# Parallel rotary attention and block-quantised SiLU feed-forward over normalised tokens

A Trainium2 kernel in raw Bass, and a series of changes to it. Each change is traced through the code, then its result is given.

The kernel runs four parts in turn: `weights_part` quantises and transposes the feed-forward weights and splits the weights into high and low halves, `ffn_part` normalises the tokens and runs the gated feed-forward, `attention_part` runs rotary attention, and `output_part` projects and adds the stored rest. Each engine has its own instruction stream inside a block, and counted semaphores order the streams. In `attention_part` a step handles one batch and one pair of heads in 16 slots; each slot scores a query tile, applies the exponent, transposes `prob` in two groups through `t_ps`, and multiplies by the values. The same slots also prepare the next step: `PROJECT` slots write a projection into `a_ps`, and `TURN` slots transpose the rotated queries and keys from `yrot` into `a_ps`, from which the scalar and vector engines take the high and low parts. `v_low` and `qk_low` count the drained projections and turns, and the tensor engine waits on them before it writes `a_ps` again.

## The inputs

The reference program's inputs, by name, type and shape:

~~~text
L0_attn_queries: float32 [4, 1024, 256]
L0_attn_Wq: float32 [256, 1024]
L0_attn_Wkv: float32 [256, 2048]
L0_attn_Wout: float32 [1024, 256]
L0_attn_bout: float32 [256]
L0_ffn_w_gate: float32 [704, 256]
L0_ffn_w_up: float32 [704, 256]
L0_ffn_w_down: float32 [256, 704]
~~~

## The kernel

This version passes the check below. Parts that the changes do not touch are left out, as marked.

~~~python
from contextlib import ExitStack
import numpy as np
import concourse.bass as bass
from concourse import mybir
F32 = mybir.dt.float32
F32R = mybir.dt.float32r
I32 = mybir.dt.int32
ALU = mybir.AluOpType
ACT = mybir.ActivationFunctionType
AX = mybir.AxisListType
P = 128
BATCH, SEQ, D = 4, 1024, 256
HEADS, DH, ROT = 16, 64, 32
INNER = HEADS * DH
FF = 704
BLOCK16 = 16
TOK = BATCH * SEQ
TILES = TOK // P
DC = D // P
FT = -(-FF // P)
FPAD = FT * P
FH = FF // 2
PAIRS = INNER // P
STEPS = BATCH * PAIRS
QT = SEQ // P
WP = 3 * P
GRP = 4
GCOL = GRP * P
SCALE = DH ** -0.5
EPS = 1e-5
EXPONENT = 0x7F800000
ROUND_AT = 1.5 * 2.0 ** 22
TIE_DOWN = 1.0 + 2.0 ** -21
HI, LO = 0, 1
PARTS = ((HI, HI), (LO, HI), (HI, LO))
class Chain:
    def __init__(self, eng, sem):
        self.eng, self.sem, self.base, self.n = eng, sem, 0, 0
    def turn(self, base):
        self.base, self.n = base, 0
    def mark(self, ins):
        ins.then_inc(self.sem, 1)
        self.n += 1
    def wait(self):
        self.eng.wait_ge(self.sem, self.base + self.n)
    def link(self, ins, beside=None):
        self.mark(ins)
        if beside:
            beside()
        self.wait()
def blocks(ap):
    return ap.rearrange("p (n c) -> p n c", c=BLOCK16)
def spread(ap):
    return ap.unsqueeze(2).to_broadcast([P, ap.shape[1], BLOCK16])
def scale_steps(v, src, tmp):
    nb = src.shape[1] // BLOCK16
    amax, scale, inv = (a[:, 0:nb] for a in tmp[0:3])
    return [
        lambda: v.tensor_reduce(amax, blocks(src), axis=AX.X, op=ALU.max, apply_absolute_value=True),
        lambda: v.tensor_scalar(scale, amax, 1.0 / 6.0, 1e-12, ALU.mult, ALU.max),
        lambda: v.tensor_scalar(inv, scale, TIE_DOWN, None, ALU.mult),
        lambda: v.reciprocal(inv, inv),
    ]
def block_scales(nc, chain, src, tmp, beside=()):
    for k, step in enumerate(scale_steps(nc.vector, src, tmp)):
        chain.link(step(), beside[k] if k < len(beside) else None)
# ... lines 67 to 78 left out
def round_blocks(nc, chain, src, dst, tmp, beside=()):
    *steps, last = round_steps(nc.vector, nc.vector, src, dst, tmp)
    for k, step in enumerate(steps):
        chain.link(step(), beside[k] if k < len(beside) else None)
    return last()
SCALE_OPS = 4
ROUND_OPS = 5
X_OPS = SCALE_OPS + 2
QUANT_OPS = SCALE_OPS + ROUND_OPS
def weights_part(nc, sb, psum, sem, io, kept):
# ... lines 89 to 113 left out
    def outputs(n, kind, w, c):
        src = ps[n % 2]
        if kind == "gu":
            yield src[:, 0:FF], [wgT[:, h, c, w, :] for h in (HI, LO)]
        else:
            k = min(4, FT - c)
            yield src[:, 0:k * D], [wdT[:, h, c * D:(c + k) * D] for h in (HI, LO)]
    with nc.Block() as block:
        @block.sync
        def _(sp):
            full = FF // P
            for w, name in enumerate(("w_gate", "w_up")):
                rows = w_in[:, w, :].rearrange("p (t k) -> p t k", k=D)
                sp.dma_start(rows[:, 0:full, :],
                             io[name][0:full * P, :].rearrange("(t p) k -> p t k", p=P)).then_inc(w_ff_in[w], 16)
                sp.dma_start(rows[0:FF - full * P, full, :], io[name][full * P:FF, :]).then_inc(w_ff_in[w], 16)
            sp.dma_start(wd_in[:, :].rearrange("p (o k) -> p o k", o=DC)[:, :, 0:FF],
                         io["w_down"].rearrange("(o p) k -> p o k", p=P)).then_inc(w_ff_in[2], 16)
# ... lines 132 to 139 left out
            for pr in range(PAIRS):
                u = pr % 2
                if pr >= 2:
                    sp.wait_ge(wp_low, pr - 1)
                sp.dma_start(wp_in[:, u, :], io["w_pairs"][pr]).then_inc(wp_loaded[u], 16)
                if pr >= 1:
                    sp.wait_ge(wp_low, pr)
                    sp.dma_start(io["wp_scratch"][pr - 1], wp_hl[:, 1 - u, :, :].bitcast(F32)).then_inc(wp_stored[1 - u], 16)
            sp.wait_ge(wp_low, PAIRS)
            sp.dma_start(io["wp_scratch"][PAIRS - 1], wp_hl[:, 1, :, :].bitcast(F32)).then_inc(wp_stored[1], 16)
            for u in range(2):
                sp.wait_ge(wp_stored[u], 16 * PAIRS // 2)
            sp.wait_ge(tables_in, 48)
        @block.gpsimd
        def _(pool):
            used, full = FF % P, FF // P
            nc.gpsimd.memset(w_in[used:P, :, full * D:FT * D], 0.0).then_inc(pads, 1)
            pool.wait_ge(pads, 1)
            nc.gpsimd.memset(wd_in[:, :].rearrange("p (o k) -> p o k", o=DC)[:, :, FF:FPAD], 0.0).then_inc(pads, 1)
            for pr in range(PAIRS):
                u = pr % 2
                pool.wait_ge(wp_high, pr + 1)
                nc.gpsimd.tensor_tensor(wp_hl[:, u, LO, :], wp_in[:, u, :], wp_hl[:, u, HI, :].bitcast(F32),
                                        ALU.subtract).then_inc(wp_low, 1)
# ... lines 164 to 166 left out
        def _(dve):
            chain = Chain(dve, chain_s)
            def low_parts(n):
                dve.wait_ge(high_out, n + 1)
                for src, dst in outputs(n, *units[n]):
                    last = nc.vector.tensor_tensor(dst[LO], src, dst[HI].bitcast(F32), ALU.subtract)
                last.then_inc(low_out, 1)
            def statistics(k):
                if k == 0:
                    dve.wait_ge(x_in, 16)
                for t in range(GRP * k, GRP * (k + 1)):
                    nc.vector.bn_stats(stats[:, t, :], x_all[:, t * D:(t + 1) * D]).then_inc(stats_done, 1)
# ... lines 179 to 199 left out
            chain.link(v.tensor_tensor(total, even, odd, ALU.add))
            chain.link(v.tensor_scalar(mean[:, :], total, 0.5, None, ALU.mult))
            chain.link(v.tensor_tensor(diff, even, odd, ALU.subtract))
            chain.link(v.tensor_tensor(spread, stats[:, :, 2], stats[:, :, 5], ALU.add))
            chain.link(v.scalar_tensor_tensor(out=diff, in0=diff, scalar=0.25, in1=diff, op0=ALU.mult, op1=ALU.mult))
            chain.link(v.scalar_tensor_tensor(out=var, in0=spread, scalar=1.0 / D, in1=diff, op0=ALU.mult, op1=ALU.add))
            v.tensor_scalar(var, var, EPS, None, ALU.add).then_inc(var_ready, 1)
            dve.wait_ge(sd_ready, 1)
            chain.link(v.reciprocal(root, root))
            chain.link(v.tensor_tensor(total, root, root, ALU.mult))
            chain.link(v.scalar_tensor_tensor(out=total, in0=total, scalar=-0.5, in1=var, op0=ALU.mult, op1=ALU.mult))
            chain.link(v.scalar_tensor_tensor(out=rstd[:, :], in0=total, scalar=1.5, in1=root, op0=ALU.add, op1=ALU.mult))
            for n in range(4, len(units)):
                low_parts(n)
        @block.scalar
        def _(act):
            def high_parts(n):
                act.wait_ge(turned, n + 1)
                for src, dst in outputs(n, *units[n]):
                    last = nc.scalar.activation(dst[HI], src, ACT.Copy)
                last.then_inc(high_out, 1)
            def high_pair(pr):
                u = pr % 2
                act.wait_ge(wp_loaded[u], 16 * (pr // 2 + 1))
                if pr >= 2:
                    act.wait_ge(wp_stored[u], 16 * (pr // 2))
                nc.scalar.activation(wp_hl[:, u, HI, :], wp_in[:, u, :], ACT.Copy).then_inc(wp_high, 1)
            for pairs, tiles in (((0, 1), (0, 1)), ((2, 3), (2, 3)), ((4, 5, 6, 7), ())):
                for pr in pairs:
                    high_pair(pr)
                for n in tiles:
                    high_parts(n)
            act.wait_ge(wo_loaded, 16)
            nc.scalar.activation(wo[:, HI, :], wo_in[:, :], ACT.Copy).then_inc(wo_high, 1)
            for n in range(4, len(units)):
                high_parts(n)
            act.wait_ge(var_ready, 1)
            nc.scalar.activation(ln[4][:, :], ln[3][:, :], ACT.Sqrt).then_inc(sd_ready, 1)
        @block.tensor
        def _(pe):
            pe.wait_ge(tables_in, 48)
            for n, (kind, w, c) in enumerate(units):
                pe.wait_ge(quantised, w + 1 if kind == "gu" else 3)
                if n >= 2:
                    pe.wait_ge(low_out, n - 1)
                dst = ps[n % 2]
                if kind == "gu":
                    for t in range(FT):
                        last = nc.tensor.transpose(dst[:, t * P:(t + 1) * P],
                                                   wq8[:, w, t * D + c * P:t * D + (c + 1) * P], ident[:, :])
                else:
                    for j in range(c, min(c + 4, FT)):
                        for o in range(DC):
                            at = (j - c) * D + o * P
                            last = nc.tensor.transpose(dst[:, at:at + P],
                                                       wd8[:, o * FPAD + j * P:o * FPAD + (j + 1) * P], ident[:, :])
                last.then_inc(turned, 1)
def ffn_part(nc, sb, psum, sem, io, kept):
    NG = TILES // GRP
    xn = sb("xn", [P, 2, GRP * D], F32)
    xq = sb("xq", [P, 2, GRP * D], F32)
    tmp = tuple(sb(f"f_{name}", [P, GRP * D // n], F32)
                for name, n in (("amax", BLOCK16), ("scale", BLOCK16), ("inv", BLOCK16), ("y", 1), ("m", 1)))
    xtmp = tuple(sb(f"x_{name}", [P, GRP * D // n], F32)
                 for name, n in (("amax", BLOCK16), ("scale", BLOCK16), ("inv", BLOCK16), ("y", 1), ("m", 1)))
    xnT = sb("xnT", [P, GRP, 2, DC, P], F32R)
    xqT = sb("xqT", [P, GRP, 2, DC, P], F32R)
    sg = sb("sg", [P, FF], F32)
    h = sb("h", [P, FF], F32)
    hq = sb("hq", [P, FPAD], F32)
    hT = sb("hT", [P, 2, FT, P], F32R)
    xb = sb("xb", [P, 2, GRP * D], F32)
    res = sb("res", [P, 2, D], F32)
    turn = psum("turn", [P, 2 * 512], F32)
    x_ps = psum("x_ps", [P, 512], F32)
    gate_ps = psum("gate_ps", [P, 2, 512], F32)
    up_ps = psum("up_ps", [P, 2, 512], F32)
    down_ps = psum("down_ps", [P, 512], F32)
    chain_s, pool_chain = sem("f_chain"), sem("f_pool_chain")
    pad_zero, first_ready = sem("pad_zero"), sem("first_ready")
    x_normed, x_steps, y_ready, group_ready = sem("x_normed"), sem("x_steps"), sem("y_ready"), sem("group_ready")
    x_turned, x_high, x_low = sem("x_turned"), sem("x_high"), sem("x_low")
    xn_stored = sem("xn_stored")
    bias_added = sem("bias_added")
    gate_up, silu_done, h_done, hq_ready = sem("gate_up"), sem("silu_done"), sem("h_done"), sem("hq_ready")
    h_turned, h_high, h_low, down_done = sem("h_turned"), sem("h_high"), sem("h_low"), sem("down_done")
    res_ready, res_stored = sem("res_ready"), [sem(f"res_stored{i}") for i in range(2)]
    x_all, mean, rstd, ident = kept["x_all"], kept["mean"], kept["rstd"], kept["ident"]
    wgT, wdT = kept["wgT"], kept["wdT"]
    def groups(eng, group):
        group(0, 0)
        group(1, 1)
        with eng.Fori(1, NG // 2 - 1) as n:
            group(n * 2, 0)
            group(n * 2 + 1, 1)
        group(NG - 2, 0)
        group(NG - 1, 1)
    def ahead(g, k):
        return type(g) is not int or g + k < NG
    def x_parts(t):
        for to, c0 in ((xnT, 0), (xqT, 2 * P)):
            yield to[:, t], x_ps[:, c0:c0 + 2 * P].rearrange("p (c n) -> p c n", c=DC)
    with nc.Block() as block:
        @block.vector
        def _(dve):
# ... lines 305 to 327 left out
            def low_x(n, t, i):
                if i == 0:
                    dve.wait_ge(x_high, n + 1)
                to, src = list(x_parts(t))[i]
                ins = nc.vector.tensor_tensor(to[:, LO], src, to[:, HI].bitcast(F32), ALU.subtract)
                if i == 1:
                    ins.then_inc(x_low, 1)
            def low_h(n):
                dve.wait_ge(h_high, n + 1)
                nc.vector.tensor_tensor(hT[:, LO, :, :], turn[:, 0:FPAD].rearrange("p (c n) -> p c n", c=FT),
                                        hT[:, HI, :, :].bitcast(F32), ALU.subtract).then_inc(h_low, 1)
            def add_rest(g, u, t):
                dve.wait_ge(down_done, g * GRP + t + 1)
                dve.wait_ge(bias_added, g + 1)
                if not (type(g) is int and g * GRP + t < 2):
                    dve.wait_ge(res_stored[t % 2], 16 * (g * 2 + t // 2))
                nc.vector.tensor_tensor(res[:, t % 2, :], down_ps[:, 0:D], xb[:, u, t * D:(t + 1) * D],
                                        ALU.add).then_inc(res_ready, 1)
            def group(g, u):
                chain.turn(first_ops + g * GRP * QUANT_OPS)
                for t in range(GRP):
# ... lines 349 to 366 left out
                    round_blocks(nc, chain, h[:, :], hq[:, 0:FF], tmp,
                                 [None] * 3 + x_low_steps).then_inc(hq_ready, 1)
                    if t:
                        add_rest(g, u, t - 1)
                    elif not (type(g) is int and g == 0):
                        add_rest(g - 1, 1 - u, GRP - 1)
            nc.vector.memset(hq[:, FF:FPAD], 0.0).then_inc(pad_zero, 1)
            for t in range(GRP):
                chain.mark(normalise(0, 0, t))
# ... lines 376 to 390 left out
        def _(pool):
            chain = Chain(pool, pool_chain)
            def prepare(g, u):
                chain.turn((g - 1) * 2)
                scaled, _, _, added, rounded, last = round_steps(nc.gpsimd, nc.vector, xn[:, u, :], xq[:, u, :], xtmp)
                pool.wait_ge(x_steps, X_OPS * (g - 1) + SCALE_OPS)
                scaled().then_inc(y_ready, 1)
                pool.wait_ge(x_steps, X_OPS * g)
                chain.link(added())
                chain.link(rounded())
                last().then_inc(group_ready, 1)
            def bias(g, u):
                nc.gpsimd.tensor_tensor(xb[:, u, :], x_all[:, bass.ds(g * GRP * D, GRP * D)], kept["bout"][:, :],
                                        ALU.add).then_inc(bias_added, 1)
            def group(g, u):
                if ahead(g, 1) and not (type(g) is int and g == 0):
                    pool.wait_ge(res_ready, g * GRP)
                if ahead(g, 2):
                    prepare(g + 2, u)
                if ahead(g, 1):
                    bias(g + 1, 1 - u)
            prepare(1, 1)
            bias(0, 0)
            groups(pool, group)
        @block.scalar
        def _(act):
            def high_x(n, t):
                act.wait_ge(x_turned, n + 1)
                if t == 0 and not (type(n) is int and n == 0):
                    act.wait_ge(xn_stored, 4 * n)
                for to, src in x_parts(t):
                    ins = nc.scalar.activation(to[:, HI], src, ACT.Copy)
                ins.then_inc(x_high, 1)
            def silu(n):
                act.wait_ge(gate_up, n + 1)
                if not (type(n) is int and n == 0):
                    act.wait_ge(h_done, n)
                nc.scalar.activation(sg[:, :].rearrange("p (a n) -> p a n", a=2), gate_ps[:, :, 0:FH],
                                     ACT.Silu).then_inc(silu_done, 1)
            def group(g, u):
                for t in range(GRP):
                    n = g * GRP + t
                    if t + 1 < GRP or ahead(g, 1):
                        silu(n + 1)
                    if ahead(g, 1):
                        high_x(n + GRP, t)
                    act.wait_ge(h_turned, n + 1)
                    if not (type(n) is int and n == 0):
                        act.wait_ge(down_done, n)
                    nc.scalar.activation(hT[:, HI, :, :], turn[:, 0:FPAD].rearrange("p (c n) -> p c n", c=FT),
                                         ACT.Copy).then_inc(h_high, 1)
            for t in range(GRP):
                high_x(t, t)
            silu(0)
            groups(act, group)
        @block.tensor
        def _(pe):
            def turn_x(n, u, t):
                if not (type(n) is int and n == 0):
                    pe.wait_ge(x_low, n)
                for i, src in enumerate((xn, xq)):
                    for c in range(DC):
                        ins = nc.tensor.transpose(x_ps[:, (DC * i + c) * P:(DC * i + c + 1) * P],
                                                  src[:, u, t * D + c * P:t * D + (c + 1) * P], ident[:, :])
                ins.then_inc(x_turned, 1)
            def gate_and_up(n, t):
                pe.wait_ge(x_low, n + 1)
                for w, ps in enumerate((gate_ps, up_ps)):
                    if not (type(n) is int and n == 0):
                        pe.wait_ge(h_done if w else silu_done, n)
                    for a in range(2):
                        k = 0
# ... lines 463 to 469 left out
            def down(n):
# ... lines 471 to 474 left out
                for hs, ws in PARTS:
                    for j in range(FT):
                        ins = nc.tensor.matmul(down_ps[:, 0:D], hT[:, hs, j, :], wdT[:, ws, j * D:(j + 1) * D],
                                               start=k == 0, stop=k == 3 * FT - 1)
                        k += 1
                ins.then_inc(down_done, 1)
            def group(g, u):
                for t in range(GRP):
# ... lines 483 to 492 left out
                    for j in range(FT):
                        ins = nc.tensor.transpose(turn[:, j * P:(j + 1) * P], hq[:, j * P:(j + 1) * P], ident[:, :])
                    ins.then_inc(h_turned, 1)
            pe.wait_ge(pad_zero, 1)
            pe.wait_ge(first_ready, 1)
# ... lines 498 to 504 left out
            def store_x(g):
                sp.wait_ge(x_low, (g + 1) * GRP)
                sp.dma_start(io["xn_scratch"][bass.ds(g * GRP, GRP)].rearrange("t p n -> p t n"),
                             xnT[:, :, :, :, :].rearrange("p t h c n -> p t (h c n)").bitcast(F32)).then_inc(xn_stored, 16)
            def group(g, more):
                for t in range(GRP):
                    n = g * GRP + t
                    if more and t == GRP - 1:
                        store_x(g + 1)
                    sp.wait_ge(res_ready, n + 1)
                    sp.dma_start(io["part_scratch"][bass.ds(n, 1)].rearrange("t p n -> p (t n)"),
                                 res[:, t % 2, :]).then_inc(res_stored[t % 2], 16)
# ... lines 517 to 523 left out
def attention_part(nc, sb, psum, sem, io, kept):
# ... lines 525 to 544 left out
    o_ps = psum("o_ps", [P, 512], F32)
    a_ps = psum("a_ps", [P, 512], F32)
    x_loaded = [sem(f"x_loaded{t}") for t in range(QT)]
    w_loaded = [sem(f"w_loaded{i}") for i in range(2)]
    scored, max_done, exp_done = sem("scored"), sem("max_done"), sem("exp_done")
    turned, high_out, low_out = sem("p_turned"), sem("p_high_out"), sem("p_low_out")
    pv_done, low_moved, o_added, normed = sem("pv_done"), sem("low_moved"), sem("o_added"), sem("normed")
    inv_done, inv_stored = sem("inv_done"), sem("inv_stored")
    inv_spread = [sem(f"inv_spread{i}") for i in range(2)]
    o_stored = [sem(f"o_stored{i}") for i in range(2)]
    projected, products, rotated, passed = sem("projected"), sem("products"), sem("rotated"), sem("passed")
    v_high, v_low = sem("v_high"), sem("v_low")
    qk_turned, qk_high, qk_low = sem("qk_turned"), sem("qk_high"), sem("qk_low")
    PROJECT = {slot: t for t, slot in enumerate((0, 1, 3, 5, 7, 9, 10, 11))}
    TURN = {slot: t for t, slot in enumerate((2, 4, 6, 8, 10, 11, 12, 13))}
    LAST_TURN = max(TURN)
    assert LAST_TURN < 2 * QT - 2
    def turn_at(i, last):
        if i not in TURN or last:
            return None
        return 0 if i == LAST_TURN else 1 if i in PROJECT else 2
    def so_far(slots, i):
        return sum(slot <= i for slot in slots)
    def group_of(first, gg, back):
        return not first or gg >= back
    def steps(eng, half_step):
        half_step(0, 0, True, False)
        half_step(1, 1, False, False)
        with eng.Fori(1, STEPS // 2 - 1) as n:
            half_step(n * 2, 0, False, False)
            half_step(n * 2 + 1, 1, False, False)
        half_step(STEPS - 2, 0, False, False)
        half_step(STEPS - 1, 1, False, True)
    def q_view(ap):
        return ap[:, 0:2 * P].rearrange("p (c n) -> p c n", c=2)
    def k_view(ap):
        return ap[:, 2 * P:4 * P].rearrange("p (c n) -> p c n", c=2)
    with nc.Block() as block:
        @block.tensor
        def _(pe):
            def project(s, a, t):
                pe.wait_ge(x_loaded[t], 16 * (s + 1))
                pe.wait_ge(w_loaded[a], 8 * (s - a) + 16)
                if not (type(s) is int and s == 0 and t == 0):
                    pe.wait_ge(v_low, s * QT + t)
                k = 0
# ... lines 591 to 595 left out
                ins.then_inc(projected, 1)
            def turn(s, t, bank):
                pe.wait_ge(rotated, s * QT + t + 1)
                pe.wait_ge(passed, s * QT + t + 1)
                for c in range(4):
                    ins = nc.tensor.transpose(bank[:, c * P:(c + 1) * P],
                                              yrot[:, t % 2, c, :, :].rearrange("p k d -> p (k d)"), ident[:, :])
                ins.then_inc(qk_turned, 1)
            def turn_beside(s, t, projections):
                pe.wait_ge(v_low, s * QT + projections)
                pe.wait_ge(qk_low, s * QT + t)
                turn(s, t, a_ps)
            def scores(a, i, at):
                for half in range(2):
                    for n, k in enumerate((k_hi[a], k_lo[a])):
                        ins = nc.tensor.matmul(s_ps[at % 2][:, half, :], q_hl[a][:, i // QT, (i % QT) * P:(i % QT + 1) * P],
                                               k[:, i // QT, half * 512:(half + 1) * 512], start=n == 0, stop=n == 1)
                ins.then_inc(scored, 1)
            def values(first_step, s, gg, j, va, head, buf):
# ... lines 615 to 618 left out
                for kt in (2 * j, 2 * j + 1):
                    for part in (HI, LO):
                        ins = nc.tensor.matmul(o_ps[:, :], v_hl[va][:, kt, head, :, :].rearrange("p h d -> p (h d)"),
                                               pT[buf][:, part, kt, :], start=kt == 0 and part == HI,
                                               stop=kt == QT - 1 and part == LO)
                ins.then_inc(pv_done, 1)
            def half_step(s, a, first, last):
                for i in range(2 * QT):
                    pe.wait_ge(exp_done, 16 * s + i + 1)
                    if i < 2 * QT - 2:
                        scores(a, i + 2, i)
                    elif not last:
                        if i == 2 * QT - 2:
                            pe.wait_ge(qk_low, (s + 2) * QT)
                        scores(1 - a, i + 2 - 2 * QT, i)
                    for half in range(3):
                        if half == turn_at(i, last):
                            turn_beside(s + 1, TURN[i], so_far(PROJECT, i - 1))
                        if half == 2:
                            break
                        if not (first and i == 0):
                            pe.wait_ge(low_out, 32 * s + 2 * (i - 1) + half + 1)
                        for k in range(4):
                            kt = 4 * half + k
                            ins = nc.tensor.transpose(t_ps[half][:, k * P:(k + 1) * P],
                                                      prob[i % 2][:, kt * P:(kt + 1) * P], ident[:, :])
                        ins.then_inc(turned, 1)
                    gg, j = divmod(i, GRP)
                    if group_of(first, gg, 1):
                        va, head = (a, (gg - 1) // 2) if gg else (1 - a, 1)
                        values(first, s, gg, j, va, head, (gg + 1) % 2)
                    if i in PROJECT and not last:
                        pe.wait_ge(qk_low, (s + 1) * QT + so_far(TURN, i))
                        project(s + 1, 1 - a, PROJECT[i])
            project(0, 0, 0)
            for t in range(QT):
                if t + 1 < QT:
                    project(0, 0, t + 1)
                if t >= 2:
                    pe.wait_ge(qk_low, t - 1)
                turn(0, t, t_ps[t % 2])
            pe.wait_ge(qk_low, QT)
            scores(0, 0, 0)
# ... lines 662 to 666 left out
        def _(act):
            def split_v(s, a, t, first):
                act.wait_ge(projected, s * QT + t + 1)
                plain = a_ps[:, 0:4 * DH].rearrange("p (c k n) -> p c k n", c=4, k=1)[:, :, :, ROT:DH]
                nc.scalar.activation(yrot[:, t % 2, :, :, ROT:DH], plain.to_broadcast([P, 4, 2, DH - ROT]),
                                     ACT.Copy).then_inc(passed, 1)
                if not first:
                    act.wait_ge(pv_done, 16 * (s - 1) + t // 2 - 3)
                nc.scalar.activation(v_hl[a][:, t, :, HI, :], a_ps[:, 2 * P:3 * P].rearrange("p (c n) -> p c n", c=2),
                                     ACT.Copy).then_inc(v_high, 1)
            def split_qk(s, a, t, bank):
                act.wait_ge(qk_turned, s * QT + t + 1)
                nc.scalar.activation(q_hl[a][:, :, t * P:(t + 1) * P], q_view(bank), ACT.Copy, scale=SCALE)
                nc.scalar.activation(k_hi[a][:, :, t * P:(t + 1) * P], k_view(bank), ACT.Copy).then_inc(qk_high, 1)
            def exponent(n, i):
                act.wait_ge(max_done, n)
                nc.scalar.activation(prob[i % 2][:, :], s_ps[i % 2][:, :, :].rearrange("p a n -> p (a n)"), ACT.Exp,
                                     bias=neg_max[:, i % 2:i % 2 + 1],
                                     accum_out=sums[:, i % 8:i % 8 + 1]).then_inc(exp_done, 1)
            def move_low(groups):
                act.wait_ge(pv_done, groups * GRP)
                nc.scalar.activation(lowsum[:, :], o_ps[DH:P, :], ACT.Copy).then_inc(low_moved, 1)
            def half_step(s, a, first, last):
                for i in range(2 * QT):
                    gg, j = divmod(i, GRP)
                    if j == 0 and group_of(first, gg, 2):
                        move_low(4 * s + gg - 1)
                    if not (last and i == 2 * QT - 1):
                        exponent(16 * s + i + 2, i + 1)
                    for half in range(3):
                        if half == turn_at(i, last):
                            split_qk(s + 1, 1 - a, TURN[i], a_ps)
                        if half == 2:
                            break
                        act.wait_ge(turned, 32 * s + 2 * i + half + 1)
                        nc.scalar.activation(pT[gg % 2][:, HI, 4 * half:4 * half + 4, j * P:(j + 1) * P],
                                             t_ps[half][:, :].rearrange("p (k n) -> p k n", k=4),
                                             ACT.Copy).then_inc(high_out, 1)
                    if i in PROJECT and not last:
                        split_v(s + 1, 1 - a, PROJECT[i], first)
            split_v(0, 0, 0, True)
            for t in range(QT):
                if t + 1 < QT:
                    split_v(0, 0, t + 1, True)
                split_qk(0, 0, t, t_ps[t % 2])
            exponent(1, 0)
            steps(act, half_step)
            move_low(4 * STEPS - 1)
            move_low(4 * STEPS)
        @block.vector
        def _(dve):
            def rotate(s, a, t):
                dve.wait_ge(v_high, s * QT + t + 1)
                cs = rope[:, t * 2 * ROT:(t + 1) * 2 * ROT].rearrange("p (k c n) -> p k c n", k=1, c=2)
                src = a_ps[:, 0:4 * DH].rearrange("p (c k n) -> p c k n", c=4, k=1)
                nc.vector.tensor_tensor(ab[:, t % 2, :, :, :], src[:, :, :, 0:ROT].to_broadcast([P, 4, 2, ROT]),
                                        cs.to_broadcast([P, 4, 2, ROT]), ALU.mult).then_inc(products, 1)
                nc.vector.tensor_tensor(v_hl[a][:, t, :, LO, :], a_ps[:, 2 * P:3 * P].rearrange("p (c n) -> p c n", c=2),
                                        v_hl[a][:, t, :, HI, :].bitcast(F32), ALU.subtract).then_inc(v_low, 1)
            def split_qk(s, a, t, bank):
                dve.wait_ge(qk_high, s * QT + t + 1)
                q = q_hl[a][DH:P, :, t * P:(t + 1) * P]
                nc.vector.scalar_tensor_tensor(out=q, in0=q_view(bank)[DH:P], scalar=SCALE, in1=q.bitcast(F32),
                                               op0=ALU.mult, op1=ALU.subtract)
                nc.vector.tensor_tensor(k_lo[a][:, :, t * P:(t + 1) * P], k_view(bank),
                                        k_hi[a][:, :, t * P:(t + 1) * P].bitcast(F32), ALU.subtract).then_inc(qk_low, 1)
            def maximum(n, i):
                dve.wait_ge(scored, n)
                nc.vector.tensor_reduce(neg_max[:, i % 2:i % 2 + 1], s_ps[i % 2][:, :, :], axis=AX.XY, op=ALU.max,
                                        negate=True).then_inc(max_done, 1)
            def add_low(groups, head, buf, free):
                dve.wait_ge(low_moved, groups)
                if free:
                    dve.wait_ge(normed, groups - 2)
                nc.vector.tensor_tensor(o_raw[head * DH:(head + 1) * DH, buf, :], o_ps[0:DH, :], lowsum[:, :],
                                        ALU.add).then_inc(o_added, 1)
            def invert(groups, buf, free):
                dve.wait_ge(exp_done, GRP * groups)
                if free:
                    dve.wait_ge(normed, groups - 2)
                nc.vector.reciprocal(inv_sum[:, buf * GRP:(buf + 1) * GRP],
                                     sums[:, buf * GRP:(buf + 1) * GRP]).then_inc(inv_done, 1)
            def half_step(s, a, first, last):
                for i in range(2 * QT):
                    gg, j = divmod(i, GRP)
                    if j == 0:
                        if group_of(first, gg, 2):
                            add_low(4 * s + gg - 1, (gg // 2 + 1) % 2, gg % 2, group_of(first, gg, 4))
                        if group_of(first, gg, 1):
                            invert(4 * s + gg, (gg + 1) % 2, group_of(first, gg, 3))
                    if not (last and i >= 2 * QT - 2):
                        maximum(16 * s + i + 3, i)
                    if turn_at(i, last) in (0, 1):
                        split_qk(s + 1, 1 - a, TURN[i], a_ps)
                    for half in range(2):
                        dve.wait_ge(high_out, 32 * s + 2 * i + half + 1)
                        to = pT[gg % 2][:, :, 4 * half:4 * half + 4, j * P:(j + 1) * P]
                        nc.vector.tensor_tensor(to[:, LO], t_ps[half][:, :].rearrange("p (k n) -> p k n", k=4),
                                                to[:, HI].bitcast(F32), ALU.subtract).then_inc(low_out, 1)
                    if turn_at(i, last) == 2:
                        split_qk(s + 1, 1 - a, TURN[i], a_ps)
                    if i in PROJECT and not last:
                        rotate(s + 1, 1 - a, PROJECT[i])
            rotate(0, 0, 0)
            for t in range(QT):
                if t + 1 < QT:
                    rotate(0, 0, t + 1)
                split_qk(0, 0, t, t_ps[t % 2])
            maximum(1, 0)
            maximum(2, 1)
            steps(dve, half_step)
            add_low(4 * STEPS - 1, 1, 0, True)
            invert(4 * STEPS, 1, True)
            add_low(4 * STEPS, 1, 1, True)
        @block.gpsimd
        def _(pool):
            def add_products(s, t):
                pool.wait_ge(products, s * QT + t + 1)
                pairs = ab[:, t % 2, :, :, :].rearrange("p c k (j e) -> p c k j e", e=2)
                out = yrot[:, t % 2, :, :, 0:ROT].rearrange("p c k (j e) -> p c k j e", e=2)
                for e in range(2):
                    cos, sin = pairs[:, :, 0:1, :, e], pairs[:, :, 1:2, :, 1 - e]
                    twice = [P, 4, 2, ROT // 2]
                    ins = nc.gpsimd.tensor_tensor(out[:, :, :, :, e], cos.to_broadcast(twice), sin.to_broadcast(twice), ALU.add)
                ins.then_inc(rotated, 1)
                pool.wait_ge(rotated, s * QT + t + 1)
            def normalise(groups, head, buf, loads, free):
# ... lines 794 to 800 left out
                pool.wait_ge(normed, groups)
            def half_step(s, a, first, last):
                for i in range(2 * QT):
                    gg, j = divmod(i, GRP)
                    if j == 0 and group_of(first, gg, 2):
                        normalise(4 * s + gg - 1, (gg // 2 + 1) % 2, gg % 2, 2 * s + gg // 2, group_of(first, gg, 4))
                    if i in PROJECT and not last:
                        add_products(s + 1, PROJECT[i])
# ... lines 809 to 815 left out
            def load_w(at, a):
                sp.dma_start(w[a][:, :, :, :].rearrange("p h c n -> p (h c n)").bitcast(F32),
                             io["wp_scratch"][bass.ds(at, 1)].rearrange("t p h n -> p (t h n)")).then_inc(w_loaded[a], 16)
            def load_x(at, t):
                sp.dma_start(xT[:, t, :, :, :].rearrange("p h c n -> p (h c n)").bitcast(F32),
                             io["xn_scratch"][bass.ds(at, 1)].rearrange("t p n -> p (t n)")).then_inc(x_loaded[t], 16)
            def spread(groups, buf, head):
                sp.wait_ge(inv_done, groups)
                sp.dma_start(io["inv_scratch"][buf].rearrange("(j p) -> p j", p=P),
                             inv_sum[:, buf * GRP:(buf + 1) * GRP],
                             allow_slow_non_contiguous=True).then_inc(inv_stored, 16)
                sp.wait_ge(inv_stored, 16 * groups)
                sp.dma_start(inv_row[head * DH:(head + 1) * DH, buf, :],
                             io["inv_scratch"][buf].partition_broadcast(DH)).then_inc(inv_spread[buf], 16)
            def store(groups, s, head, buf):
                sp.wait_ge(normed, groups)
                sp.dma_start(io["o_scratch"][bass.ds(s, 1), head * DH:(head + 1) * DH, buf * GCOL:(buf + 1) * GCOL].rearrange("s p n -> p (s n)"),
                             o_norm[head * DH:(head + 1) * DH, buf, :]).then_inc(o_stored[buf], 16)
# ... lines 834 to 870 left out
def output_part(nc, sb, psum, sem, io, kept):
# ... lines 872 to 881 left out
    def turns(eng, step):
        for u in range(2):
            step(0, u, True)
        with eng.Fori(1, BATCH) as b:
            for u in range(2):
                step(b, u, False)
    with nc.Block() as block:
# ... lines 889 to 899 left out
            def store(b, u):
                sp.wait_ge(out_ready, GRP * (b * 2 + u + 1))
                sp.dma_start(io["out"][bass.ds((b * 2 + u) * GRP, GRP)].rearrange("t p n -> p t n"),
                             out[u][:, :, :]).then_inc(stored[u], 16)
# ... lines 904 to 913 left out
        @block.scalar
        def _(act):
            def step(b, u, first):
                act.wait_ge(o_loaded[u], 16 * (b + 1))
                if not first:
                    act.wait_ge(mult_done, GRP * (b * 2 + u - 1))
                for t in range(GRP):
                    nc.scalar.activation(o_hl[u][:, HI, :, t * P:(t + 1) * P], o_in[u][:, :, t * P:(t + 1) * P],
                                         ACT.Copy).then_inc(o_high, 1)
            turns(act, step)
        @block.vector
        def _(dve):
            def split(n, u):
                for t in range(GRP):
                    cols = slice(t * P, (t + 1) * P)
                    dve.wait_ge(o_high, n * GRP + t + 1)
                    nc.vector.tensor_tensor(o_hl[u][:, LO, :, cols], o_in[u][:, :, cols],
                                            o_hl[u][:, HI, :, cols].bitcast(F32), ALU.subtract).then_inc(o_low, 1)
            def sums(b, u, first):
                dve.wait_ge(rest_loaded[u], 16 * (b + 1))
                if not first:
                    dve.wait_ge(stored[u], 16 * b)
                for t in range(GRP):
                    dve.wait_ge(mult_done, (b * 2 + u) * GRP + t + 1)
                    nc.vector.tensor_tensor(out[u][:, t, :], ps[t][:, 0:D], rest[u][:, t, :], ALU.add).then_inc(out_ready, 1)
# ... lines 939 to 966 left out
def build(nc, io):
    with ExitStack() as whole:
        def keep(name, shape, dt):
            return whole.enter_context(nc.sbuf_tensor(name, shape, dt))
        def sem(name):
            return whole.enter_context(nc.semaphore(name))
# ... lines 973 to 977 left out
        def part(body):
            with ExitStack() as ctx:
                body(nc,
                     lambda name, shape, dt: ctx.enter_context(nc.sbuf_tensor(name, shape, dt)),
                     lambda name, shape, dt: ctx.enter_context(nc.psum_tensor(name, shape, dt)),
                     sem, io, kept)
        with ExitStack() as early:
            def hold(name, shape, dt):
                kept[name] = early.enter_context(nc.sbuf_tensor(name, shape, dt))
# ... lines 987 to 996 left out
def shape_constants():
    inv_freq = (np.float32(1.0) / np.float32(10000.0) ** (np.arange(0, ROT, 2, dtype=np.float32) / np.float32(ROT))).astype(np.float32)
    ang = np.arange(SEQ, dtype=np.float32)[:, None] * inv_freq[None, :]
    cos, sin = np.cos(ang), np.sin(ang)
    table = np.stack([np.stack([cos, cos], -1), np.stack([sin, -sin], -1)], 1).reshape(QT, P, 2 * ROT)
    table = table.transpose(1, 0, 2).reshape(P, QT * 2 * ROT)
    return np.concatenate([np.eye(P, dtype=np.float32), table.astype(np.float32)], 1)
def kernel(L0_attn_queries, L0_attn_Wq, L0_attn_Wkv, L0_attn_Wout, L0_attn_bout, L0_ffn_w_gate, L0_ffn_w_up, L0_ffn_w_down):
    import concourse.bacc as bacc
    from concourse.bass_utils import run_bass_kernel_spmd
    def by_pair(w):
        return np.asarray(w).reshape(DC, P, PAIRS, P).transpose(2, 1, 0, 3)
# ... lines 1009 to 1022 left out
    io = {k[len("in_"):]: nc.dram_tensor(k, a.shape, F32, kind="ExternalInput").ap() for k, a in arrays.items()}
    io["out"] = nc.dram_tensor("out", (TILES, P, D), F32, kind="ExternalOutput").ap()
    io["wp_scratch"] = nc.dram_tensor("wp_scratch", (PAIRS, P, 2, DC * WP), F32).ap()
    io["xn_scratch"] = nc.dram_tensor("xn_scratch", (TILES, P, 2 * DC * P), F32).ap()
    io["part_scratch"] = nc.dram_tensor("part_scratch", (TILES, P, D), F32).ap()
    io["o_scratch"] = nc.dram_tensor("o_scratch", (STEPS, P, SEQ), F32).ap()
    io["inv_scratch"] = nc.dram_tensor("inv_scratch", (2, GCOL), F32).ap()
# ... lines 1030 to 1033 left out
~~~

## The check

Each version is built for the chip and then run in the instruction-level simulator with its race detector on. The run must end, and the outputs must be finite and agree with the reference within bounds. A version can fail by a data race (a PSUM bank conflict among them), a semaphore race, a deadlock, NaN or inf, wrong values, a read of memory that it has not written, or a refusal by the build. The simulator fills memory that was never written with NaN and refuses most reads of bytes that still belong to an earlier tile.

## Change 1, to the kernel above

~~~diff
--- before.py
+++ after.py
@@ -631,11 +631,9 @@
                         if i == 2 * QT - 2:
                             pe.wait_ge(qk_low, (s + 2) * QT)
                         scores(1 - a, i + 2 - 2 * QT, i)
-                    for half in range(3):
-                        if half == turn_at(i, last):
+                    for half in range(2):
+                        if half and i in TURN and not last:
                             turn_beside(s + 1, TURN[i], so_far(PROJECT, i - 1))
-                        if half == 2:
-                            break
                         if not (first and i == 0):
                             pe.wait_ge(low_out, 32 * s + 2 * (i - 1) + half + 1)
                         for k in range(4):
~~~

On the tensor engine, `half_step` now issues every `turn_beside` between the two groups of `prob` transposes, while the scalar and vector engines keep the positions given by `turn_at`. Two things are to be checked: whether the waits on `turned`, `qk_turned`, `qk_high` and `low_out` form no cycle at any slot, and whether `a_ps` is fully read before each moved `turn_beside` writes it.

At slots 2, 4, 6, 8 and 12 the turn now stands before the second group. Its waits on `v_low`, `qk_low`, `rotated` and `passed` are fed by projections and turns of earlier slots, and the second group waits on `low_out` 32s + 2i, which slot i - 1 supplies. So both `turned` counts and `qk_turned` are issued, whichever the scalar engine awaits first.

At slot 13 the scalar and vector engines wait for `qk_turned` and `qk_high` before their halves. The tensor engine's first group needs `low_out` 32s + 25 and the turn needs `qk_low` 8(s + 1) + 7, both from slot 12. Nothing from slot 13 of the other engines is needed, so no cycle forms. Slots 10 and 11 keep their place.

A projection in `a_ps` is read by `split_v` and then `rotate`, whose last read raises `v_low`. A turn is read by both `split_qk`, and the vector one raises `qk_low` after waiting for `qk_high`. `turn_beside` waits for `v_low` of every projection up to slot i - 1 and `qk_low` of every earlier turn. No moved slot is in `PROJECT`, so nothing else writes between.

Verdict: it passes the check.

Result: the version passed the check.

## Change 2, to the kernel above

~~~diff
--- before.py
+++ after.py
@@ -562,7 +562,7 @@
     def turn_at(i, last):
         if i not in TURN or last:
             return None
-        return 0 if i == LAST_TURN else 1 if i in PROJECT else 2
+        return 0 if i == LAST_TURN else 1 if i in PROJECT or i + 1 == LAST_TURN else 2
     def so_far(slots, i):
         return sum(slot <= i for slot in slots)
     def group_of(first, gg, back):
~~~

The change makes `turn_at` return 1 instead of 2 for the slot just before `LAST_TURN`, which moves that slot's turn on all three engines that call it. Two things are to be checked: whether the last projection has left `a_ps` before the turn at slot 12 overwrites it, and whether the waits on `qk_turned`, `qk_high`, `high_out` and `low_out` at slots 12 and 13 can all be met.

The last projection, tile 7, is issued at the end of slot 11. `split_v` reads it and raises `v_high`; `rotate` waits for that and raises `v_low` with its last read. At slot 12 `turn_beside` receives `so_far(PROJECT, 11)` = 8, so it waits for `v_low` 8(s + 1) + 8. It also waits for `qk_low` 8(s + 1) + 6, which slot 11's `split_qk` supplies. Both waits stand before the transposes, wherever the turn sits in the slot, so `a_ps` is free.

At slot 12 the two groups need `low_out` 32s + 23 and 32s + 24, both from slot 11, and the turn needs `rotated` for tile 6, projected at slot 10. The tensor engine therefore issues group, turn, group without any vector work of slot 12. The scalar engine takes them in that order: copy, `split_qk`, copy. The vector engine calls `split_qk` first, gets `qk_high`, and then finds both `high_out` counts.

At slot 13 the turn comes first and needs `qk_low` 8(s + 1) + 7, raised at slot 12. The groups need `low_out` 32s + 25 and 32s + 26, raised after it. Every wait is met.

Verdict: it passes the check.

Result: the version passed the check.

## Change 3, to the kernel above

~~~diff
--- before.py
+++ after.py
@@ -421,6 +421,12 @@
                 for to, src in x_parts(t):
                     ins = nc.scalar.activation(to[:, HI], src, ACT.Copy)
                 ins.then_inc(x_high, 1)
+            def high_h(n):
+                act.wait_ge(h_turned, n + 1)
+                if not (type(n) is int and n == 0):
+                    act.wait_ge(down_done, n)
+                nc.scalar.activation(hT[:, HI, :, :], turn[:, 0:FPAD].rearrange("p (c n) -> p c n", c=FT),
+                                     ACT.Copy).then_inc(h_high, 1)
             def silu(n):
                 act.wait_ge(gate_up, n + 1)
                 if not (type(n) is int and n == 0):
@@ -434,11 +440,8 @@
                         silu(n + 1)
                     if ahead(g, 1):
                         high_x(n + GRP, t)
-                    act.wait_ge(h_turned, n + 1)
                     if not (type(n) is int and n == 0):
-                        act.wait_ge(down_done, n)
-                    nc.scalar.activation(hT[:, HI, :, :], turn[:, 0:FPAD].rearrange("p (c n) -> p c n", c=FT),
-                                         ACT.Copy).then_inc(h_high, 1)
+                        high_h(n - 1)
             for t in range(GRP):
                 high_x(t, t)
             silu(0)
~~~

The change moves the scalar engine's copy of `turn` into `hT` to a function `high_h` and calls it one tile later, after `silu(n + 1)` and `high_x`. Two things are to be checked: whether `silu(n + 1)` can have its `gate_up` and `h_done` counts before `high_h(n - 1)` has run, and whether `h_high` reaches the count that `low_h` awaits for every tile.

`silu(n + 1)` waits on `gate_up` at n + 2 and `h_done` at n + 1, counts that concern `gate_ps`, `up_ps`, `sg` and `h`. The moved copy raises only `h_high`, which no wait in `silu`, `high_x` or the printed part of `gate_and_up` names. This place does not decide, because the other one comes out a count short however far the engines get.

`groups` runs groups 0 and 1, two trips of two groups, then 6 and 7: eight groups of four tiles, 32 in all. `high_h(n - 1)` is skipped at n = 0 and called for n = 1 to 31, so it copies tiles 0 to 30. It is the only instruction that raises `h_high`, and nothing follows `groups(act, group)` on the scalar engine in this block. `h_high` ends at 31.

`low_h(31)` waits for 32, and the vector engine parks there. Only `low_h` raises `h_low`, so the `LO` half that `down(31)` reads through `PARTS` is never made. `add_rest` for tile 31 is not reached, `res_ready` stays at 31, and the sync engine waits for 32 before its last store. The scalar engine has no increment left to give, so the run cannot end.

Verdict: it deadlocks.

Result: the version deadlocked.

~~~text
DeadlockException: Deadlock detected!
simulate(): machine quiescent with 6 timeline(s) still parked — deadlock:
  The program has branches, so an instruction said to be still to come may never run.
  Core 0: DVE is stuck at I-1579 (TensorTensor, kernel.py:337): h_high (Sem140) is 31 and must be >= 32. Everything found on this core that adds to it has run; ACT I-1963 (Activation, kernel.py:428) is the last in program order.
  Core 0: SP is stuck at I-3500 (DMACopy, kernel.py:518): res_ready (Sem143) is 31 and must be >= 32. DVE I-1583 (TensorTensor, kernel.py:344) would add 1, but comes 2 instructions after I-1579, where DVE is stuck.
[cut]
~~~

## Change 4, on top of change 1

~~~diff
--- before.py
+++ after.py
@@ -218,21 +218,19 @@
                 for src, dst in outputs(n, *units[n]):
                     last = nc.scalar.activation(dst[HI], src, ACT.Copy)
                 last.then_inc(high_out, 1)
-            def high_pair(pr):
+            for n in range(4):
+                high_parts(n)
+            for pr in range(PAIRS):
                 u = pr % 2
+                if pr == 4:
+                    for n in range(4, len(units)):
+                        high_parts(n)
                 act.wait_ge(wp_loaded[u], 16 * (pr // 2 + 1))
                 if pr >= 2:
                     act.wait_ge(wp_stored[u], 16 * (pr // 2))
                 nc.scalar.activation(wp_hl[:, u, HI, :], wp_in[:, u, :], ACT.Copy).then_inc(wp_high, 1)
-            for pairs, tiles in (((0, 1), (0, 1)), ((2, 3), (2, 3)), ((4, 5, 6, 7), ())):
-                for pr in pairs:
-                    high_pair(pr)
-                for n in tiles:
-                    high_parts(n)
             act.wait_ge(wo_loaded, 16)
             nc.scalar.activation(wo[:, HI, :], wo_in[:, :], ACT.Copy).then_inc(wo_high, 1)
-            for n in range(4, len(units)):
-                high_parts(n)
             act.wait_ge(var_ready, 1)
             nc.scalar.activation(ln[4][:, :], ln[3][:, :], ACT.Sqrt).then_inc(sd_ready, 1)
         @block.tensor
@@ -555,14 +553,9 @@
     projected, products, rotated, passed = sem("projected"), sem("products"), sem("rotated"), sem("passed")
     v_high, v_low = sem("v_high"), sem("v_low")
     qk_turned, qk_high, qk_low = sem("qk_turned"), sem("qk_high"), sem("qk_low")
-    PROJECT = {slot: t for t, slot in enumerate((0, 1, 3, 5, 7, 9, 10, 11))}
-    TURN = {slot: t for t, slot in enumerate((2, 4, 6, 8, 10, 11, 12, 13))}
-    LAST_TURN = max(TURN)
-    assert LAST_TURN < 2 * QT - 2
-    def turn_at(i, last):
-        if i not in TURN or last:
-            return None
-        return 0 if i == LAST_TURN else 1 if i in PROJECT else 2
+    PROJECT = {11 * t // 7: t for t in range(QT)}
+    TURN = {slot + 2: t for slot, t in PROJECT.items()}
+    assert max(TURN) < 2 * QT - 2
     def so_far(slots, i):
         return sum(slot <= i for slot in slots)
     def group_of(first, gg, back):
@@ -691,11 +684,9 @@
                         move_low(4 * s + gg - 1)
                     if not (last and i == 2 * QT - 1):
                         exponent(16 * s + i + 2, i + 1)
-                    for half in range(3):
-                        if half == turn_at(i, last):
+                    for half in range(2):
+                        if half and i in TURN and not last:
                             split_qk(s + 1, 1 - a, TURN[i], a_ps)
-                        if half == 2:
-                            break
                         act.wait_ge(turned, 32 * s + 2 * i + half + 1)
                         nc.scalar.activation(pT[gg % 2][:, HI, 4 * half:4 * half + 4, j * P:(j + 1) * P],
                                              t_ps[half][:, :].rearrange("p (k n) -> p k n", k=4),
@@ -754,15 +745,13 @@
                             invert(4 * s + gg, (gg + 1) % 2, group_of(first, gg, 3))
                     if not (last and i >= 2 * QT - 2):
                         maximum(16 * s + i + 3, i)
-                    if turn_at(i, last) in (0, 1):
-                        split_qk(s + 1, 1 - a, TURN[i], a_ps)
                     for half in range(2):
+                        if half and i in TURN and not last:
+                            split_qk(s + 1, 1 - a, TURN[i], a_ps)
                         dve.wait_ge(high_out, 32 * s + 2 * i + half + 1)
                         to = pT[gg % 2][:, :, 4 * half:4 * half + 4, j * P:(j + 1) * P]
                         nc.vector.tensor_tensor(to[:, LO], t_ps[half][:, :].rearrange("p (k n) -> p k n", k=4),
                                                 to[:, HI].bitcast(F32), ALU.subtract).then_inc(low_out, 1)
-                    if turn_at(i, last) == 2:
-                        split_qk(s + 1, 1 - a, TURN[i], a_ps)
                     if i in PROJECT and not last:
                         rotate(s + 1, 1 - a, PROJECT[i])
             rotate(0, 0, 0)
~~~

The change reorders the scalar engine's weight copies in `weights_part`, computes `PROJECT` and `TURN` by formula, and places `split_qk` between the halves on the scalar and vector engines. Two things are to be checked: whether the new order of `high_parts`, pair copies and the `wo` copy leaves every wait reachable, and whether `a_ps` and `yrot` are free at each new projection and turn slot.

In `weights_part` the units keep their order and the square root stays last; the pair copies and `wo` move around them. Unit n needs `turned`, and for it the tensor engine needs `low_out` n - 1, which rests on `high_out` of unit n - 2 and earlier. Pair copies need `wp_loaded` and `wp_stored`, fed by the sync and Pool pair loops. The feed-forward loads and both memsets stand before those loops, and no load follows the sync loop, so no semaphore that a unit awaits rests on a pair. `low_parts(4)` and later follow `sd_ready`, but the square root, which already stood behind all the units' copies, does not wait for them. Every wait is reachable.

`PROJECT` becomes 0, 1, 3, 4, 6, 7, 9, 11 and `TURN` 2, 3, 5, 6, 8, 9, 11, 13. A turn waits for `v_low` of all projections in earlier slots. A projection, last in its slot, waits for `qk_low` of `so_far(TURN, i)` turns, its own slot's included. All three engines place the turn between the halves, and with these waits, a turn's wait for `qk_low` of every earlier turn and a projection's wait for `v_low` of every earlier projection, `a_ps` is drained before each write. Tile t + 2 is projected at 3, 4, 6, 7, 9, 11, after tile t's turn at 2, 3, 5, 6, 8, 9, so `yrot` is free.

Verdict: it passes the check.

Result: the version passed the check.

## Change 5, on top of change 1

~~~diff
--- before.py
+++ after.py
@@ -691,11 +691,9 @@
                         move_low(4 * s + gg - 1)
                     if not (last and i == 2 * QT - 1):
                         exponent(16 * s + i + 2, i + 1)
-                    for half in range(3):
-                        if half == turn_at(i, last):
+                    for half in range(2):
+                        if half and i in TURN and not last:
                             split_qk(s + 1, 1 - a, TURN[i], a_ps)
-                        if half == 2:
-                            break
                         act.wait_ge(turned, 32 * s + 2 * i + half + 1)
                         nc.scalar.activation(pT[gg % 2][:, HI, 4 * half:4 * half + 4, j * P:(j + 1) * P],
                                              t_ps[half][:, :].rearrange("p (k n) -> p k n", k=4),
~~~

On the scalar engine, `half_step` now calls `split_qk` between the two halves at every turn slot, while the vector engine keeps the positions given by `turn_at`. Two things are to be checked: whether the vector engine's order of waits on `qk_high` and `high_out` can be met at each kind of slot, and whether `a_ps` stays unwritten until both engines' `split_qk` have read it.

The vector engine calls `split_qk` before its halves at slots 10, 11 and 13, where `turn_at` returns 1 or 0, and after them at slots 2, 4, 6, 8 and 12. For the first kind it awaits `qk_high`, which the scalar engine raises after its first copy. That copy needs the tensor engine's first group, which waits on `low_out` 32s + 2i - 1 from slot i - 1. The turn needs `v_low`, `qk_low`, `rotated` and `passed` from earlier slots. So `qk_high` arrives without vector work of slot i, and both `high_out` counts follow.

For the second kind the vector engine awaits `high_out` twice. The second copy stands behind the scalar `split_qk`, whose `qk_turned` comes from the turn between the groups. The second group needs `low_out` 32s + 2i, again from slot i - 1. `qk_high` is already raised when the vector engine asks for it.

`qk_low` is raised only by the vector `split_qk`, after it has waited for `qk_high`, so it covers both engines' reads. The next writer of `a_ps` is a projection, which waits for `so_far(TURN, i)` turns, or a turn, which waits for `qk_low` of tiles 0 to t - 1. Neither can write earlier.

Verdict: it passes the check.

Result: the version passed the check.

## Change 6, to the kernel above

~~~diff
--- before.py
+++ after.py
@@ -763,8 +763,6 @@
                         to = pT[gg % 2][:, :, 4 * half:4 * half + 4, j * P:(j + 1) * P]
                         nc.vector.tensor_tensor(to[:, LO], t_ps[half][:, :].rearrange("p (k n) -> p k n", k=4),
                                                 to[:, HI].bitcast(F32), ALU.subtract).then_inc(low_out, 1)
-                    if turn_at(i, last) == 2:
-                        split_qk(s + 1, 1 - a, TURN[i], a_ps)
                     if i in PROJECT and not last:
                         rotate(s + 1, 1 - a, PROJECT[i])
             rotate(0, 0, 0)
~~~

The change removes the vector engine's call of `split_qk` after the two halves, the one made where `turn_at` returns 2. Two things are to be checked: whether `qk_low` still reaches each count that `turn_beside`, `project` and `scores` depend on, and whether the low parts in `q_hl` and `k_lo` are written for every tile of a step before `scores` reads them.

`turn_at` returns 2 at slots 2, 4, 6, 8 and 12, the turns of tiles 0, 1, 2, 3 and 6. The vector engine's `split_qk` is the only instruction that raises `qk_low`. The opening loop raises it to 8. In the first half step, slot 2's `turn_beside` needs `qk_low` at 8 and issues its turn, and the scalar engine raises `qk_high` to 9, but nothing raises `qk_low`.

At slot 3 the tensor engine finishes its groups and reaches the projection of tile 2, which waits for `qk_low` at `(s + 1) * QT + so_far(TURN, i)` = 8 + 1 = 9. The scalar engine's `split_v` for that tile waits for `projected` 11, which stands at 10. The vector engine's `rotate` waits for `v_high` 11. Its next remaining `split_qk` is at slot 10, behind that `rotate`. Tensor waits for vector, vector for scalar, scalar for tensor: the circle is closed.

The second place is also broken: `k_lo[1]` would lack tiles 0, 1, 2, 3 and 6, and the low rows of `q_hl[1]` would keep high parts there. `scores` reads them only from slot 14, so the stop at slot 3 comes first.

Verdict: it deadlocks.

Result: the version deadlocked.

~~~text
DeadlockException: Deadlock detected!
simulate(): machine quiescent with 31 timeline(s) still parked — deadlock:
  core 0 I-3744: parked on SemWait { wait: SyncWait { sync_type: semaphore, id: 180, ant_name: Some("qk_low"), wait_mode: sem_ge_imm, wait_value: Some(9), wait_reg: None }, receive_overhead_ns: 12 }
  core 0 I-6603: parked on SemWait { wait: SyncWait { sync_type: semaphore, id: 172, ant_name: Some("projected"), wait_mode: sem_ge_imm, wait_value: Some(11), wait_reg: None }, receive_overhead_ns: 8 }
  core 0 I-6604: parked on DeviceAcquire { device: Engine { engine: Activation, component: WAIT_STAGE }, role: OTHER, parts: DeviceParts { mask: 65535, mode: 0 } }
  core 0 I-6606: parked on DeviceAcquire { device: Engine { engine: Activation, component: WAIT_STAGE }, role: OTHER, parts: DeviceParts { mask: 65535, mode: 0 } }
[cut]
~~~
